# Token tower's first-layer spectral lift: spectrum regrouped per image, with matching scratch views, zeroing, evacuation into `spec` and host weight packing

A Trainium2 kernel in raw Bass, reviewed for correctness before it was run.

## The reference

~~~python
import numpy as np
import jax
import jax.numpy as jnp
def _softmax(x, axis=-1):
    return jax.nn.softmax(x, axis=axis)
def _gelu(x):
    return jax.nn.gelu(x, approximate=True)
def _silu(x):
    return jax.nn.silu(x)
def _sigmoid(x):
    return jax.nn.sigmoid(x)
def _layernorm(x, axis=-1, eps=1e-05):
    m = jnp.mean(x, axis=axis, keepdims=True)
    v = jnp.var(x, axis=axis, keepdims=True)
    return (x - m) / jnp.sqrt(v + eps)
def _scatter_add(tgt, idx, src, axis=0):
    return tgt.at[idx].add(src)
def _segment_sum(src, seg, n):
    return jax.ops.segment_sum(src, seg, n)
kernel_name = 'mk_vit_tower_d1_tok_img256_r4_7facf1'
def setup_inputs(seed: int=0):
    np.random.seed(seed)
    _w = jnp.asarray
    def _rec_inputs():
        import jax
        import jax.numpy as jnp
        _rk = jax.random.key(seed)
        x = -0.000596345 + 1.00056 * jax.random.normal(jax.random.fold_in(_rk, 1), (64, 64, 64, 3), jnp.float32)
        return x
    x = _rec_inputs()
    def _L0_tok_setup():
        import jax, jax.numpy as jnp
        import numpy as np
        M1 = 20
        M2 = 20
        def _spectral_conv(x, w):
            B, Cin, H, W = x.shape
            x_ft = jnp.fft.rfft2(x, norm='ortho')
            out = jnp.einsum('bixy,ioxy->boxy', x_ft[:, :, :M1, :M2], w.astype(x_ft.dtype))
            out_ft = jnp.zeros((B, w.shape[1], H, W // 2 + 1), dtype=x_ft.dtype)
            out_ft = out_ft.at[:, :, :M1, :M2].set(out)
            return jnp.fft.irfft2(out_ft, s=(H, W), norm='ortho')
        def _gelu(x):
            return jax.nn.gelu(x, approximate=False)
        key = jax.random.key(seed)
        ks = jax.random.split(key, 16)
        B, H, W, width = (16, 64, 64, 32)
        scale = 1.0 / (width * width)
        d = {}
        d['coords'] = jax.random.normal(ks[0], (B, H, W, 3), dtype=jnp.float32)
        d['fc0_w'] = jax.random.normal(ks[1], (3, width), dtype=jnp.float32) * 0.1
        d['fc0_b'] = jnp.zeros((width,), dtype=jnp.float32)
        for i in range(4):
            d[f'sw{i}'] = scale * jax.random.normal(ks[2 + i], (width, width, M1, M2), dtype=jnp.float32)
            d[f'cw{i}'] = jax.random.normal(ks[6 + i], (width, width), dtype=jnp.float32) * 0.1
            d[f'cb{i}'] = jnp.zeros((width,), dtype=jnp.float32)
        d['fc1_w'] = jax.random.normal(ks[10], (width, 64), dtype=jnp.float32) * 0.1
        d['fc1_b'] = jnp.zeros((64,), dtype=jnp.float32)
        d['fc2_w'] = jax.random.normal(ks[11], (64, 1), dtype=jnp.float32) * 0.1
        d['fc2_b'] = jnp.zeros((1,), dtype=jnp.float32)
        return d
    _L0_tok_all = _L0_tok_setup()
    _L0_tok_in = {k: v for k, v in _L0_tok_all.items() if k in ('fc0_w', 'fc0_b', 'sw0', 'cw0', 'cb0', 'sw1', 'cw1', 'cb1', 'sw2', 'cw2', 'cb2', 'sw3', 'cw3', 'cb3', 'fc1_w', 'fc1_b', 'fc2_w', 'fc2_b')}
    del _L0_tok_all
    def _L0_attn_setup():
        import jax, jax.numpy as jnp
        import numpy as np
        import math
        B, S, D = (4, 1024, 64)
        key = jax.random.key(seed)
        ks = jax.random.split(key, 9)
        s = 1.0 / math.sqrt(D)
        return {'src': jax.random.normal(ks[0], (B, S, D), dtype=jnp.float32), 'Wq': jax.random.normal(ks[1], (D, D), dtype=jnp.float32) * s, 'bq': jax.random.normal(ks[2], (D,), dtype=jnp.float32) * s, 'Wk': jax.random.normal(ks[3], (D, D), dtype=jnp.float32) * s, 'bk': jax.random.normal(ks[4], (D,), dtype=jnp.float32) * s, 'Wv': jax.random.normal(ks[5], (D, D), dtype=jnp.float32) * s, 'bv': jax.random.normal(ks[6], (D,), dtype=jnp.float32) * s, 'Wo': jax.random.normal(ks[7], (D, D), dtype=jnp.float32) * s, 'bo': jax.random.normal(ks[8], (D,), dtype=jnp.float32) * s}
    _L0_attn_all = _L0_attn_setup()
    _L0_attn_in = {k: v for k, v in _L0_attn_all.items() if k in ('Wq', 'bq', 'Wk', 'bk', 'Wv', 'bv', 'Wo', 'bo')}
    del _L0_attn_all
    def _L0_ffn_setup():
        import jax, jax.numpy as jnp
        import numpy as np
        B, S, H, F, E, K = (8, 1024, 64, 128, 16, 2)
        EPS = 1e-05
        key = jax.random.key(seed)
        ks = jax.random.split(key, 9)
        sc = 0.02
        return {'x': jax.random.normal(ks[0], (B, S, H), dtype=jnp.float32), 'gate_w': jax.random.normal(ks[1], (H, E), dtype=jnp.float32) * sc, 'gate_b': jnp.zeros((E,), dtype=jnp.float32), 'w1': jax.random.normal(ks[2], (E, H, F), dtype=jnp.float32) * sc, 'b1': jnp.zeros((E, F), dtype=jnp.float32), 'w2': jax.random.normal(ks[3], (E, F, H), dtype=jnp.float32) * sc, 'b2': jnp.zeros((E, H), dtype=jnp.float32), 'gamma': jnp.ones((H,), dtype=jnp.float32), 'beta': jnp.zeros((H,), dtype=jnp.float32)}
    _L0_ffn_all = _L0_ffn_setup()
    _L0_ffn_in = {k: v for k, v in _L0_ffn_all.items() if k in ('gate_w', 'gate_b', 'w1', 'b1', 'w2', 'b2', 'gamma', 'beta')}
    del _L0_ffn_all
    return {'x': x, 'L0_tok_fc0_w': _L0_tok_in['fc0_w'], 'L0_tok_fc0_b': _L0_tok_in['fc0_b'], 'L0_tok_sw0': _L0_tok_in['sw0'], 'L0_tok_cw0': _L0_tok_in['cw0'], 'L0_tok_cb0': _L0_tok_in['cb0'], 'L0_tok_sw1': _L0_tok_in['sw1'], 'L0_tok_cw1': _L0_tok_in['cw1'], 'L0_tok_cb1': _L0_tok_in['cb1'], 'L0_tok_sw2': _L0_tok_in['sw2'], 'L0_tok_cw2': _L0_tok_in['cw2'], 'L0_tok_cb2': _L0_tok_in['cb2'], 'L0_tok_sw3': _L0_tok_in['sw3'], 'L0_tok_cw3': _L0_tok_in['cw3'], 'L0_tok_cb3': _L0_tok_in['cb3'], 'L0_tok_fc1_w': _L0_tok_in['fc1_w'], 'L0_tok_fc1_b': _L0_tok_in['fc1_b'], 'L0_tok_fc2_w': _L0_tok_in['fc2_w'], 'L0_tok_fc2_b': _L0_tok_in['fc2_b'], 'L0_attn_Wq': _L0_attn_in['Wq'], 'L0_attn_bq': _L0_attn_in['bq'], 'L0_attn_Wk': _L0_attn_in['Wk'], 'L0_attn_bk': _L0_attn_in['bk'], 'L0_attn_Wv': _L0_attn_in['Wv'], 'L0_attn_bv': _L0_attn_in['bv'], 'L0_attn_Wo': _L0_attn_in['Wo'], 'L0_attn_bo': _L0_attn_in['bo'], 'L0_ffn_gate_w': _L0_ffn_in['gate_w'], 'L0_ffn_gate_b': _L0_ffn_in['gate_b'], 'L0_ffn_w1': _L0_ffn_in['w1'], 'L0_ffn_b1': _L0_ffn_in['b1'], 'L0_ffn_w2': _L0_ffn_in['w2'], 'L0_ffn_b2': _L0_ffn_in['b2'], 'L0_ffn_gamma': _L0_ffn_in['gamma'], 'L0_ffn_beta': _L0_ffn_in['beta']}
def reference(x, L0_tok_fc0_w, L0_tok_fc0_b, L0_tok_sw0, L0_tok_cw0, L0_tok_cb0, L0_tok_sw1, L0_tok_cw1, L0_tok_cb1, L0_tok_sw2, L0_tok_cw2, L0_tok_cb2, L0_tok_sw3, L0_tok_cw3, L0_tok_cb3, L0_tok_fc1_w, L0_tok_fc1_b, L0_tok_fc2_w, L0_tok_fc2_b, L0_attn_Wq, L0_attn_bq, L0_attn_Wk, L0_attn_bk, L0_attn_Wv, L0_attn_bv, L0_attn_Wo, L0_attn_bo, L0_ffn_gate_w, L0_ffn_gate_b, L0_ffn_w1, L0_ffn_b1, L0_ffn_w2, L0_ffn_b2, L0_ffn_gamma, L0_ffn_beta):
    import jax
    import jax.numpy as jnp
    def _L0_tok_ref(coords, fc0_w, fc0_b, sw0, cw0, cb0, sw1, cw1, cb1, sw2, cw2, cb2, sw3, cw3, cb3, fc1_w, fc1_b, fc2_w, fc2_b):
        import jax, jax.numpy as jnp
        import numpy as np
        M1 = 20
        M2 = 20
        def _spectral_conv(x, w):
            B, Cin, H, W = x.shape
            x_ft = jnp.fft.rfft2(x, norm='ortho')
            out = jnp.einsum('bixy,ioxy->boxy', x_ft[:, :, :M1, :M2], w.astype(x_ft.dtype))
            out_ft = jnp.zeros((B, w.shape[1], H, W // 2 + 1), dtype=x_ft.dtype)
            out_ft = out_ft.at[:, :, :M1, :M2].set(out)
            return jnp.fft.irfft2(out_ft, s=(H, W), norm='ortho')
        def _gelu(x):
            return jax.nn.gelu(x, approximate=False)
        x = coords @ fc0_w + fc0_b
        x = jnp.transpose(x, (0, 3, 1, 2))
        for sw, cw, cb in ((sw0, cw0, cb0), (sw1, cw1, cb1), (sw2, cw2, cb2), (sw3, cw3, cb3)):
            x1 = _spectral_conv(x, sw)
            x2 = jnp.einsum('bchw,oc->bohw', x, cw) + cb[None, :, None, None]
            x = _gelu(x1 + x2)
        x = jnp.transpose(x, (0, 2, 3, 1))
        x = _gelu(x @ fc1_w + fc1_b)
        return (x @ fc2_w + fc2_b)[..., 0]
    def _L0_attn_ref(src, Wq, bq, Wk, bk, Wv, bv, Wo, bo):
        import jax, jax.numpy as jnp
        import numpy as np
        import math
        B, S, D = (4, 1024, 64)
        q = src @ Wq.T + bq
        k = src @ Wk.T + bk
        v = src @ Wv.T + bv
        row_mask = (q[:, :, 0] != 0) & (k[:, :, 0] != 0)
        mask = row_mask[:, :, None]
        scale = 1.0 / math.sqrt(D)
        scores = jnp.einsum('bid,bjd->bij', q, k) * scale
        scores = jnp.where(mask, scores, jnp.float32(-1000000000.0))
        prob = jax.nn.softmax(scores, axis=-1)
        prob = jnp.where(mask, prob, 0.0)
        out = jnp.einsum('bij,bjd->bid', prob, v)
        return out @ Wo.T + bo
    def _L0_ffn_ref(x, gate_w, gate_b, w1, b1, w2, b2, gamma, beta):
        import jax, jax.numpy as jnp
        import numpy as np
        B, S, H, F, E, K = (8, 1024, 64, 128, 16, 2)
        EPS = 1e-05
        gate_logits = x @ gate_w + gate_b
        topk_vals, topk_idx = jax.lax.top_k(gate_logits, K)
        topk_w = jax.nn.softmax(topk_vals, axis=-1)
        h = jax.nn.relu(jnp.einsum('bsh,ehf->bsef', x, w1) + b1)
        expert_out = jnp.einsum('bsef,efh->bseh', h, w2) + b2
        sel = jnp.take_along_axis(expert_out, topk_idx[:, :, :, None], axis=2)
        moe = jnp.sum(topk_w[..., None] * sel, axis=2)
        y = x + moe
        mu = jnp.mean(y, axis=-1, keepdims=True)
        var = jnp.var(y, axis=-1, keepdims=True)
        return (y - mu) / jnp.sqrt(var + EPS) * gamma + beta
    h = _L0_tok_ref(x, L0_tok_fc0_w, L0_tok_fc0_b, L0_tok_sw0, L0_tok_cw0, L0_tok_cb0, L0_tok_sw1, L0_tok_cw1, L0_tok_cb1, L0_tok_sw2, L0_tok_cw2, L0_tok_cb2, L0_tok_sw3, L0_tok_cw3, L0_tok_cb3, L0_tok_fc1_w, L0_tok_fc1_b, L0_tok_fc2_w, L0_tok_fc2_b)
    h = h + _L0_attn_ref(_layernorm(h, axis=-1), L0_attn_Wq, L0_attn_bq, L0_attn_Wk, L0_attn_bk, L0_attn_Wv, L0_attn_bv, L0_attn_Wo, L0_attn_bo)
    h = h + _L0_ffn_ref(_layernorm(h, axis=-1), L0_ffn_gate_w, L0_ffn_gate_b, L0_ffn_w1, L0_ffn_b1, L0_ffn_w2, L0_ffn_b2, L0_ffn_gamma, L0_ffn_beta)
    return h
_drawn_inputs = setup_inputs
def setup_inputs(seed=0):
    import zlib
    import numpy as np
    out = dict(_drawn_inputs(seed))
    spreads = {'L0_tok_fc0_b': (0.0, 0.8),
     'L0_tok_cb0': (0.0, 0.8),
     'L0_tok_cb1': (0.0, 0.8),
     'L0_tok_cb2': (0.0, 0.8),
     'L0_tok_cb3': (0.0, 0.8),
     'L0_tok_fc1_b': (0.0, 0.751),
     'L0_ffn_gate_b': (0.0, 0.1),
     'L0_ffn_b1': (0.0, 0.8),
     'L0_ffn_b2': (0.0, 0.1),
     'L0_ffn_gamma': (1.0, 0.2),
     'L0_ffn_beta': (0.0, 0.1)}
    factors = {'L0_tok_sw0': 8.0,
     'L0_tok_sw1': 8.0,
     'L0_tok_sw2': 8.0,
     'L0_tok_sw3': 8.0,
     'L0_tok_fc2_w': 4.018,
     'L0_attn_Wq': 8.0,
     'L0_attn_bq': 8.0,
     'L0_attn_Wk': 8.0,
     'L0_attn_bk': 8.0,
     'L0_ffn_w1': 5.112,
     'L0_ffn_w2': 3.799}
    for name, (base, spread) in spreads.items():
        noise = np.random.default_rng([zlib.crc32(name.encode()), seed]).standard_normal(out[name].shape)
        drawn = base * np.exp(spread * noise) if base else spread * noise
        out[name] = jnp.asarray(drawn.astype(out[name].dtype))
    for name, factor in factors.items():
        out[name] = (out[name] * factor).astype(out[name].dtype)
    return out
~~~

## The kernel before

This version passed the check below.

Parts that the change does not touch are left out, as marked.

~~~python
import numpy as np
import concourse.bass as bass
from concourse import mybir
from contextlib import ExitStack
IMAGES, H, W, C, MODES, LAYERS = 64, 64, 64, 32, 20, 4
GROUPS = 2
GI = IMAGES // GROUPS
Q = 4
QUADS = GI // Q
WL = W // 2
KH4, KHH = 4, MODES // 4
KHP = 32
SPEC = KHH * MODES * 2
MIXN = 10
MIXS = KHH * MODES // MIXN
MF = MIXN * 2 * GI
F1F = 64
TOK, D, E, F = IMAGES * H, 64, 16, 128
CH = 1024
CT = CH // 128
HALF = 512
EXPERT_STEPS = (CH // HALF) * E
STEPS = {"pe": 13, "act": 13, "dve": 70}
PLACE = {"var1": 5, "n1": 7, "k": 8, "sub": 13, "p0": 17, "p": 18, "o": 19, "h2": 20, "var2": 25,
         "n2_hl": 29, "diff": 39, "g": 58, "var3": 65}
EPS = 1e-5
assert GROUPS <= 2
def dft_constants():
    k, w, h = np.arange(MODES), np.arange(W), np.arange(H)
    ang_w = 2 * np.pi * np.outer(w, k) / W
    ang_h = 2 * np.pi * np.outer(h, k) / H
    cw, sw, chh, shh = np.cos(ang_w), np.sin(ang_w), np.cos(ang_h), np.sin(ang_h)
    fh = np.zeros((2, H, 2, 2, KHP))
    ih = np.zeros((2, 2, KHP, 2, H))
    for a in range(2):
        fh[a, :, a, 0, :MODES], fh[a, :, a, 1, :MODES] = chh, -shh
        ih[a, 0, :MODES, a, :], ih[a, 1, :MODES, a, :] = chh.T, -shh.T
    fw = np.zeros((2, 2, WL, MODES, 2))
    iw = np.zeros((2 * MODES, 2, 2, WL))
    twice = np.where(k == 0, 1.0, 2.0)[:, None]
    for a in range(2):
        c, s = cw[a * WL:(a + 1) * WL], sw[a * WL:(a + 1) * WL]
        fw[a, 0, :, :, 0], fw[a, 1, :, :, 0] = c, s
        fw[a, 0, :, :, 1], fw[a, 1, :, :, 1] = -s, c
        iw[0::2, a, 0], iw[1::2, a, 0] = twice * c.T, -twice * s.T
        iw[0::2, a, 1], iw[1::2, a, 1] = twice * s.T, twice * c.T
    iw3 = np.concatenate([iw.reshape(40, 128)] * 3 + [np.zeros((8, 128))])
    row = np.arange(128)[:, None]
    parts = [fh.reshape(128, 128), ih.reshape(128, 128), iw3, np.eye(128), fw.reshape(128, 40), row // 40 == 2, row // 40 < 2]
    return (np.concatenate(parts, 1) * np.array([0.125] * 384 + [1.0] * 128 + [0.125] * 40 + [1.0] * 2)).astype(np.float32)
def token_tower(nc, x_rows, x_cols, dft, mix_w, conv_w, conv_b, fc0_w, fc0_spec, fc1_w, fc1_b, fc2_w, fc2_b, h_dram):
    f32, f32r = mybir.dt.float32, mybir.dt.float32r
    ALU, ACT, AX = mybir.AluOpType, mybir.ActivationFunctionType, mybir.AxisListType
    ds = bass.ds
    with ExitStack() as ctx:
        def sb(name, shape, dt=f32):
            return ctx.enter_context(nc.sbuf_tensor(name, shape, dt))
        def sem(name):
            return ctx.enter_context(nc.semaphore(name))
        stored_b = sb("stored_b", [128, GI, 1024])
        spec = sb("spec", [128, KHH * MODES, 2, GI])
        mix_slot = [sb(f"mix_slot{u}", [128, MIXN, 128]) for u in range(2)]
        stage_b = [sb(f"stage_b{u}", [128, 8, 128]) for u in range(2)]
        stage_t = sb("stage_t", [128, KHH, 3, 40], f32r)
        pix = sb("pix", [128, 8, C, 4])
        y_sb = sb("y_sb", [128, KHP, C])
        u_sb = sb("u_sb", [128, 8, C, 4])
        tt_sb = sb("tt_sb", [120, MODES, C], f32r)
        inv_w3 = sb("inv_w3", [120, 128], f32r)
        consts = sb("consts", [128, 554])
        fwd_h, inv_h, inv_w = consts[:, 0:128], consts[:, 128:256], consts[0:120, 256:384]
        in_low, in_high = consts[0:120, 552:553], consts[0:120, 553:554]
        ident, fwd_w = consts[:, 384:512], consts[:, 512:552]
        conv_sb = sb("conv_sb", [128, LAYERS, 128])
        convb_raw = sb("convb_raw", [C, LAYERS])
        convb_sb = sb("convb_sb", [C, LAYERS])
        fc1_sb = sb("fc1_sb", [128, 2, 128])
        fc1b_sb = sb("fc1b_sb", [128, 1])
        fc2_sb = sb("fc2_sb", [128, 4, 8])
        fc2b_sb = sb("fc2b_sb", [8, 1])
        h_row = sb("h_row", [8, 2, 512])
        b_last = y_sb[:, :, :].rearrange("p a b -> p (a b)")
        g_sb = sb("g_sb", [128, 2, 512])
        stage_f = [s[:, :, :].rearrange("p a b -> p (a b)") for s in stage_b]
        x_a = [s[:, 0:Q * 96] for s in stage_f]
        x_b = [s[0:97, 512:1024] for s in stage_f]
        fc0_sb = pix[0:97, :, :, :].rearrange("p a b c -> p (a b c)")
        lift_sb = u_sb[0:97, :, :, :].rearrange("p a b c -> p (a b c)")
        y_f = y_sb[:, :, :].rearrange("p a b -> p (a b)")
        yx_sb = y_f[:, 0:KHP * 3 * Q]
        sx_sb = y_f[0:97, 512:512 + 3 * 40]
        ps = ctx.enter_context(nc.psum_tensor("ps", [128, 8, 512], f32))
        x_ps, y_ps, u_ps, t_ps = ps[:, 0:2], ps[:, 2:4], ps[:, 4:6], ps[:, 6:8]
        s_ps = ps[:, 2, 0:SPEC]
        yx_ps, sx_ps = ps[:, 2, 0:Q * 96], ps[:, 3, 0:3 * 40]
        h_ps = ps[0:8, 0, :]
        ld_const = sem("ld_const")
        init_done, inv_w_cut = sem("init_done"), sem("inv_w_cut")
        ld_x = [sem(f"ld_x{u}") for u in range(2)]
        ld_mix = [sem(f"ld_mix{u}") for u in range(2)]
        pe_x, pe_bt, pe_y, pe_s = sem("pe_x"), sem("pe_bt"), sem("pe_y"), sem("pe_s")
        pe_tt, pe_u, pe_mix, pe_fc1, pe_fc2 = sem("pe_tt"), sem("pe_u"), sem("pe_mix"), sem("pe_fc1"), sem("pe_fc2")
        act_pix, act_b, act_mix, act_g = sem("act_pix"), sem("act_b"), sem("act_mix"), sem("act_g")
        dve_tt, dve_u, dve_y = sem("dve_tt"), sem("dve_u"), sem("dve_y")
        dve_s, dve_mix, dve_cb, dve_h = sem("dve_s"), sem("dve_mix"), sem("dve_cb"), sem("dve_h")
        ld_lift = sem("ld_lift")
        pe_yx, pe_sx, pe_lift, pe_b0 = sem("pe_yx"), sem("pe_sx"), sem("pe_lift"), sem("pe_b0")
        dve_yx, dve_sx, dve_lift, dve_bias, act_b0 = sem("dve_yx"), sem("dve_sx"), sem("dve_lift"), sem("dve_bias"), sem("act_b0")
        pool_b, dve_high, dve_t = sem("pool_b"), sem("dve_high"), sem("dve_t")
        st_h = [sem(f"st_h{u}") for u in range(2)]
        counted = [pe_yx, pe_sx, pe_lift, pe_b0, dve_yx, dve_sx, dve_lift, act_b0, pe_x, pe_bt, pe_y, pe_s, pe_tt, pe_u, pe_mix, pe_fc1, pe_fc2, act_pix, act_b, act_mix, act_g,
                   dve_tt, dve_u, dve_y, dve_s, dve_mix, dve_cb, dve_h, pool_b, dve_high, dve_t, *st_h]
        passed = sem("passed")
        def after(eng, s, n):
            eng.wait_ge(s, n + 1)
        block = ctx.enter_context(nc.Block())
        def image_loop(eng, body):
            body(0, None, 0, True, False)
            with eng.Fori(0, (GI - 2) // 2) as p:
                for k in range(2):
                    body(p * 2 + (1 + k), p * 2 + k, (1 + k) % 2, False, False)
            body(GI - 1, GI - 2, (GI - 1) % 2, False, True)
        NCONST = 7
        @block.sync
        def _(sp):
            for s in counted:
                sp.sem_inc(s, 1)
            for dst, src in ((consts[:, :], dft), (conv_sb[:, :, :], conv_w),
                             (convb_raw[:, :], conv_b), (fc1_sb[:, :, :], fc1_w), (fc1b_sb[:, :], fc1_b),
                             (fc2_sb[:, :, :], fc2_w), (fc2b_sb[:, :], fc2_b.to_broadcast([8, 1]))):
                sp.dma_start(dst, src).then_inc(ld_const, 16)
            def load_x(q, u, free):
                after(sp, pe_lift, free)
                sp.dma_start(x_a[u], x_rows[ds(q, 1)].rearrange("q p f -> p (q f)")).then_inc(ld_x[u], 16)
                sp.dma_start(x_b[u], x_cols[ds(q, 1)].rearrange("q p f -> p (q f)")).then_inc(ld_x[u], 16)
            def load_mix(s, u, free):
                after(sp, pe_mix, free)
                sp.dma_start(mix_slot[u][:, :, :].rearrange("p m o -> p (m o)"),
                             mix_w[ds(s, 1)].rearrange("s p f -> p (s f)")).then_inc(ld_mix[u], 16)
            with sp.Fori(0, GROUPS) as g:
                after(sp, pe_x, g * LAYERS * GI)
                after(sp, pe_bt, g * LAYERS * GI)
                q0 = g * QUADS
                load_x(q0, 0, q0)
                sp.dma_start(fc0_sb, fc0_w).then_inc(ld_lift, 16)
                sp.dma_start(lift_sb, fc0_spec).then_inc(ld_lift, 16)
                load_x(q0 + 1, 1, q0)
                with sp.Fori(0, QUADS // 2 - 1) as p:
# ... lines 149 to 156 left out
                with sp.Fori(0, GI // 2) as p:
                    for u in range(2):
                        m = g * GI + p * 2 + u
                        after(sp, dve_h, m + 1)
                        sp.dma_start(h_dram[ds(m, 1)].rearrange("m (r c) h -> (m r) (c h)", r=8),
                                     h_row[:, u, :]).then_inc(st_h[u], 16)
            for u in range(2):
                after(sp, st_h[u], 16 * IMAGES // 2)
        @block.gpsimd
        def _(gp):
            with gp.Fori(0, GROUPS) as g:
                with gp.Fori(0, LAYERS) as layer:
# ... lines 169 to 171 left out
                    def stage(i, u, reads):
# ... lines 173 to 175 left out
                        gp.tensor_copy(stage_b[u][:, :, :].rearrange("p a b -> p (a b)"),
                                       stored_b[:, ds(i, 1), :].rearrange("p a b -> p (a b)")).then_inc(pool_b, 1)
                    stage(0, 0, None)
                    stage(1, 1, None)
# ... lines 180 to 183 left out
        def _(pe):
# ... lines 185 to 189 left out
            def transpose_pixels(n):
                after(pe, act_pix, n + 1)
                for b in range(8):
                    src = pix[:, b, :, :].rearrange("p c w -> p (c w)")
                    last = pe.transpose(t_ps[:, b // 4, (b % 4) * 128:(b % 4 + 1) * 128], src, ident)
                last.then_inc(pe_bt, 1)
            def forward_h(f):
                after(pe, dve_s, f)
                for a in range(2):
                    last = mm(y_ps[:, a, :], fwd_h, a_flat[:, a, :], start=True, stop=True)
                last.then_inc(pe_y, 1)
            def forward_w(f):
                after(pe, dve_y, f + 1)
                y = y_sb[:, :, :].rearrange("p k c -> p (k c)")
                for k in range(KHH):
                    last = mm(s_ps[:, k * 40:(k + 1) * 40], y[:, k * 128:(k + 1) * 128], fwd_w, start=True, stop=True)
                last.then_inc(pe_s, 1)
            def transpose_spec(v, n_before):
                after(pe, dve_t, v + 1)
                after(pe, act_b, n_before)
                pe.sem_inc(passed, 1)
                for k in range(KHH):
                    last = pe.transpose(t_ps[0:120, k // 4, (k % 4) * 128:(k % 4 + 1) * 128],
                                        stage_t[:, k, :, :].rearrange("p a b -> p (a b)").bitcast(f32), ident)
                last.then_inc(pe_tt, 1)
            def inverse_w(v):
                after(pe, dve_tt, v + 1)
                after(pe, dve_u, v)
                t = tt_sb[:, :, :].rearrange("p k o -> p (k o)")
                mm(u_ps[:, 0, :], inv_w3[:, :], t[:, 0:512], start=True, stop=True)
                mm(u_ps[:, 1, 0:128], inv_w3[:, :], t[:, 512:640], start=True, stop=True).then_inc(pe_u, 1)
            def conv_inverse_h(layer, u, v):
                after(pe, pool_b, v + 1)
                after(pe, dve_u, v + 1)
                wc = conv_sb[:, ds(layer, 1), :].rearrange("p a b -> p (a b)")
                uf = u_sb[:, :, :, :].rearrange("p (a b) o w -> p a (b o w)", a=2)
                for a in range(2):
                    mm(x_ps[:, a, :], inv_h, uf[:, a, :], start=True, stop=False, skip_group_check=True)
                    for b in range(4):
                        last = mm(x_ps[:, a, b * 128:(b + 1) * 128], stage_b[u][:, a * 4 + b, :], wc, start=False, stop=(b == 3), skip_group_check=True)
                last.then_inc(pe_x, 1)
            def mix(g, layer):
# ... lines 232 to 237 left out
                with pe.Fori(0, MIXS // 2) as p:
                    for u, dst in ((0, (x_ps, y_ps)), (1, (t_ps, u_ps))):
                        done = gl * (MIXS // 2) + p
                        pe.wait_ge(ld_mix[u], done * 16 + 16)
                        after(pe, (dve_mix, act_mix)[u], done)
                        for m in range(MIXN):
                            src = spec[:, ds((p * 2 + u) * MIXN + m, 1), :, :].rearrange("p a r i -> p (a r i)")
                            for k in range(2):
                                o = dst[k][0:64].rearrange("p a b -> p (a b)")[:, m * 2 * GI:(m + 1) * 2 * GI]
                                last = mm(o, mix_slot[u][:, m, k * 64:(k + 1) * 64], src, start=True, stop=True)
                        last.then_inc(pe_mix, 1)
                done = (gl + 1) * (MIXS // 2)
                after(pe, dve_mix, done)
                after(pe, act_mix, done)
            with pe.Fori(0, GROUPS) as g:
                after(pe, act_b, g * LAYERS * GI)
                pe.wait_ge(ld_lift, g * 32 + 32)
                pe.sem_inc(passed, 1)
                def quad(q, loads, u):
                    pe.wait_ge(ld_x[u], loads)
                    pe.sem_inc(passed, 1)
                    mm(yx_ps, fwd_h, x_a[u], start=True, stop=True).then_inc(pe_yx, 1)
                    def fc0(b):
                        after(pe, act_b0, q * 8 + max(b - 1, 0))
                        pe.sem_inc(passed, 1)
                        mm(x_ps[:, b % 2, :], fc0_sb[:, b * 128:(b + 1) * 128], x_b[u], start=True, stop=True).then_inc(pe_b0, 1)
                    for b in range(4):
                        fc0(b)
                    after(pe, dve_yx, q + 1)
                    after(pe, dve_sx, q)
                    pe.sem_inc(passed, 1)
                    for k, kh in enumerate((8, 8, 4)):
                        last = mm(sx_ps[0:kh * 3 * Q, k * 40:(k + 1) * 40], yx_sb[:, k * 96:k * 96 + kh * 3 * Q], fwd_w,
                                  start=True, stop=True, skip_group_check=True)
                    last.then_inc(pe_sx, 1)
                    for b in range(4, 8):
                        fc0(b)
                    after(pe, dve_sx, q + 1)
                    after(pe, dve_lift, q)
                    pe.sem_inc(passed, 1)
                    for i in range(Q):
                        for k in range(KHH):
                            rows = (97, 96, 48)[k // 2]
                            o = (i % 2) * SPEC + k * 40
                            last = mm(t_ps[:, i // 2, o:o + 40], lift_sb[0:rows, ((k % 2) * Q + i) * 128:((k % 2) * Q + i + 1) * 128],
                                      sx_sb[0:rows, (k // 2) * 40:(k // 2 + 1) * 40], start=True, stop=True, skip_group_check=True)
                    last.then_inc(pe_lift, 1)
                with pe.Fori(0, QUADS // 2) as p:
                    for u in range(2):
                        quad(g * QUADS + p * 2 + u, (g * (QUADS // 2) + p) * 32 + 32, u)
                with pe.Fori(0, LAYERS - 1) as layer:
                    mix(g, layer)
                    v0, f0 = (g * LAYERS + layer) * GI, (g * (LAYERS - 1) + layer) * GI
                    transpose_spec(v0, v0)
                    inverse_w(v0)
                    def layer_pass(i, prev, u, first, last):
                        v, f = v0 + i, f0 + i
                        conv_inverse_h(layer, u, v)
                        if not last:
                            transpose_spec(v + 1, v)
                        if not first:
                            forward_w(f - 1)
                        if not last:
                            inverse_w(v + 1)
                        transpose_pixels(v)
                        forward_h(f)
                    image_loop(pe, layer_pass)
                    forward_w(f0 + GI - 1)
                mix(g, LAYERS - 1)
                v0 = (g * LAYERS + LAYERS - 1) * GI
                transpose_spec(v0, v0)
                inverse_w(v0)
                def fc1(m, c):
                    if c >= 2:
                        after(pe, act_g, m * 4 + c - 1)
                    mm(y_ps[:, c % 2, :], fc1_sb[:, c % 2, :], b_last[:, (c // 2) * 512:(c // 2 + 1) * 512],
                       start=True, stop=True).then_inc(pe_fc1, 1)
                def fc2(m, c):
                    after(pe, act_g, m * 4 + c + 1)
                    mm(h_ps, fc2_sb[:, c, :], g_sb[:, c % 2, :], start=c == 0, stop=c == 3).then_inc(pe_fc2, 1)
                def head(m, n, pixels, between):
                    after(pe, act_b, n + 1)
                    fc1(m, 0)
                    fc1(m, 1)
                    between()
                    after(pe, act_pix, pixels)
                    fc2(m, 0)
                    fc1(m, 2)
                    fc2(m, 1)
                    fc1(m, 3)
                    fc2(m, 2)
                    fc2(m, 3)
                def last_pass(i, prev, u, first, last):
                    v = v0 + i
                    after(pe, dve_h, g * GI + (0 if prev is None else prev))
                    conv_inverse_h(LAYERS - 1, u, v)
                    if not last:
                        transpose_spec(v + 1, v)
                    next_w = (lambda: None) if last else (lambda: inverse_w(v + 1))
                    if first:
                        next_w()
                    else:
                        head(g * GI + prev, v0 + prev, v + 1, next_w)
                    transpose_pixels(v)
# ... lines 342 to 346 left out
        def _(act):
            pix_f = pix[:, :, :, :].rearrange("p a c w -> p (a c w)")
            x_f = x_ps.rearrange("p a b -> p (a b)")
            t_f = t_ps.rearrange("p a b -> p (a b)")
            def to_pixels(n, func):
                after(act, pe_x, n + 1)
# ... lines 353 to 357 left out
            with act.Fori(0, GROUPS) as g:
                def stored(i):
                    return stored_b[:, ds(i, 1), :].rearrange("p a b -> p (a b)")
                with act.Fori(0, QUADS) as q:
                    for b in range(8):
                        after(act, pe_b0, (g * QUADS + q) * 8 + b + 1)
                        act.activation(stored_b[:, ds(q * Q, Q), b * 128:(b + 1) * 128],
                                       x_ps[:, b % 2, :].rearrange("p (i f) -> p i f", i=Q), ACT.Copy).then_inc(act_b0, 1)
                def mix_evac(layer):
                    with act.Fori(0, MIXS // 2) as p:
                        gl = g * LAYERS + layer
                        after(act, pe_mix, gl * MIXS + p * 2 + 2)
                        for k, src in enumerate((t_ps, u_ps)):
                            dst = spec[k * 64:(k + 1) * 64, ds((p * 2 + 1) * MIXN, MIXN), :, :].rearrange("p m r i -> p (m r i)")
                            last = act.activation(dst, src[0:64].rearrange("p a b -> p (a b)")[:, 0:MF], ACT.Copy)
                        last.then_inc(act_mix, 1)
# ... lines 374 to 381 left out
                def head(m):
                    for c in range(4):
                        after(act, pe_fc1, m * 4 + c + 1)
                        after(act, pe_fc2, m * 4 + c - 1 if c >= 2 else m * 4)
                        act.activation(g_sb[:, c % 2, :], y_ps[:, c % 2, :], ACT.Gelu, bias=fc1b_sb[:, :]).then_inc(act_g, 1)
                def last_pass(i, prev, u, first, last):
# ... lines 388 to 395 left out
        def _(dve):
            dve.memset(u_ps, 0.0).then_inc(init_done, 1)
            dve.wait_ge(ld_const, 16 * NCONST)
            dve.tensor_scalar(convb_sb[:, :], convb_raw[:, :], float(H * W) ** 0.5, None, ALU.mult).then_inc(dve_cb, 1)
            after(dve, dve_cb, 1)
            dve.wait_ge(init_done, 1)
            rounded, rest, low = (spec[0:120, 2 * k:2 * k + 2, :, :].rearrange("p a b c -> p (a b c)") for k in range(3))
            rounded = rounded.bitcast(f32r)
            dve.tensor_copy(rounded, inv_w).then_inc(inv_w_cut, 1)
# ... lines 405 to 411 left out
            def stage_spec(v, i):
                after(dve, pe_tt, v)
                src = spec[:, :, :, ds(i, 1)].rearrange("p (a k) r c -> p a (k r c)", a=KHH)
                for part in (0, 2):
                    dve.tensor_copy(stage_t[:, :, part, :], src).then_inc(dve_high, 1)
                after(dve, dve_high, 2 * v + 2)
                dve.tensor_tensor(stage_t[:, :, 1, :], src, stage_t[:, :, 0, :].bitcast(f32), ALU.subtract).then_inc(dve_t, 1)
            def copy_tt(v):
                after(dve, pe_tt, v + 1)
                after(dve, pe_u, v)
                dve.tensor_copy(tt_sb[:, :, :].rearrange("p k o -> p (k o)"),
                                t_ps[0:120].rearrange("p a b -> p (a b)")[:, 0:640]).then_inc(dve_tt, 1)
            def turn_u(v, n):
                after(dve, pe_u, v + 1)
                after(dve, pe_x, n)
                src = u_ps.rearrange("p a (k o) -> p o (a k)", o=C)
                dve.transpose(u_sb[:, :, :, :].rearrange("p b o w -> p o b w"), src).then_inc(dve_u, 1)
            def turn_y(f):
                after(dve, pe_y, f + 1)
                after(dve, pe_s, f)
                src = y_ps.rearrange("p a (b c w) -> p c (a b) w", b=4, w=4)
                dve.transpose(y_sb[:, :, :].rearrange("p k c -> p c k"), src).then_inc(dve_y, 1)
            def keep_spec(f, i):
                after(dve, pe_s, f + 1)
                dve.tensor_copy(spec[:, :, :, ds(i, 1)].rearrange("p a b c -> p (a b c)"), s_ps).then_inc(dve_s, 1)
            with dve.Fori(0, GROUPS) as g:
                dve.memset(sx_sb[96:97, :], 0.0).then_inc(dve_bias, 1)
                dve.wait_ge(dve_bias, g * 2 + 1)
                dve.memset(sx_sb[96:97, 0:1], float(H * W) ** 0.5).then_inc(dve_bias, 1)
                dve.wait_ge(dve_bias, g * 2 + 2)
                dve.sem_inc(passed, 1)
                with dve.Fori(0, QUADS) as p:
                    q = g * QUADS + p
                    after(dve, pe_yx, q + 1)
                    after(dve, pe_sx, q)
                    dve.transpose(yx_sb.rearrange("p (k m) -> p m k", k=KHP),
                                  yx_ps.rearrange("p (m w) -> p m w", w=WL)).then_inc(dve_yx, 1)
                    after(dve, pe_sx, q + 1)
                    after(dve, pe_lift, q)
                    dve.tensor_copy(sx_sb[0:96, 0:80], sx_ps[0:96, 0:80])
                    dve.tensor_copy(sx_sb[0:48, 80:120], sx_ps[0:48, 80:120]).then_inc(dve_sx, 1)
                    after(dve, pe_lift, q + 1)
                    for j in range(2):
                        last = dve.tensor_copy(
                            spec[:, :, :, ds(p * Q + j * 2, 2)].rearrange("p a b i -> p (a b) i"),
                            t_ps[:, j, 0:2 * SPEC].rearrange("p (i m) -> p m i", i=2))
                    last.then_inc(dve_lift, 1)
                def mix_evac(layer):
                    gl = g * LAYERS + layer
                    with dve.Fori(0, MIXS // 2) as p:
                        after(dve, pe_mix, gl * MIXS + p * 2 + 1)
                        for k, src in enumerate((x_ps, y_ps)):
                            dst = spec[k * 64:(k + 1) * 64, ds((p * 2) * MIXN, MIXN), :, :].rearrange("p m r i -> p (m r i)")
                            last = dve.tensor_copy(dst, src[0:64].rearrange("p a b -> p (a b)")[:, 0:MF])
                        last.then_inc(dve_mix, 1)
                    after(dve, dve_mix, (gl + 1) * (MIXS // 2))
                    mode0 = spec[0:C, 0, 0, :]
                    dve.tensor_tensor(mode0, mode0, convb_sb[:, ds(layer, 1)].to_broadcast([C, GI]), ALU.add).then_inc(dve_cb, 1)
                    after(dve, dve_cb, gl + 2)
                    after(dve, act_mix, (gl + 1) * (MIXS // 2))
                with dve.Fori(0, LAYERS - 1) as layer:
                    mix_evac(layer)
                    v0, f0 = (g * LAYERS + layer) * GI, (g * (LAYERS - 1) + layer) * GI
                    stage_spec(v0, 0)
                    copy_tt(v0)
                    turn_u(v0, v0)
                    def layer_pass(i, prev, u, first, last):
                        if not last:
                            stage_spec(v0 + i + 1, i + 1)
                            copy_tt(v0 + i + 1)
# ... lines 482 to 506 left out
def attention_and_experts(nc, h_dram, attn_w, moe_w1, moe_b1, moe_w2, moe_b2, gate_w, gate_b, selector, eye,
                          column_order, ln_gb, out):
    f32, f32r, u32 = mybir.dt.float32, mybir.dt.float32r, mybir.dt.uint32
    ALU, ACT, AX = mybir.AluOpType, mybir.ActivationFunctionType, mybir.AxisListType
    ds = bass.ds
    with ExitStack() as ctx:
        def sb(name, shape, dt=f32):
            return ctx.enter_context(nc.sbuf_tensor(name, shape, dt))
        def sem(name):
            return ctx.enter_context(nc.semaphore(name))
# ... lines 517 to 569 left out
        bank = ctx.enter_context(nc.psum_tensor("bank", [128, 8, 512], f32))
# ... lines 571 to 578 left out
        NATTN, NMOE = 4, 7
# ... lines 580 to 582 left out
        UP_BANK, GATE_BANK = (0, 1, 6), (2, 3, 7)
# ... lines 584 to 587 left out
        def _(sp):
            for s in counted:
                sp.sem_inc(s, 1)
            def load(c):
                sp.dma_start(h_in[:, :].rearrange("w (b h) -> w b h", h=H),
                             h_dram[ds(c * (CH // H), CH // H)].rearrange("b w h -> w b h")).then_inc(ld_tok, 16)
            out_rows = out.rearrange("b h w -> (b h) w").rearrange("(c t p) w -> c p t w", t=CT, p=128)
            load(0)
# ... lines 596 to 600 left out
            def store(c):
                sp.wait_ge(t_dve, STEPS["dve"] * (c + 1))
                sp.dma_start(out_rows[ds(c, 1)].rearrange("c p t w -> p (c t) w"), tok_o[:, :, :]).then_inc(st_out, 16)
            with sp.Fori(0, TOK // CH - 1) as c:
                sp.wait_ge(t_pe, c * STEPS["pe"] + 1)
# ... lines 606 to 623 left out
        def _(pe):
# ... lines 625 to 627 left out
            with pe.Fori(0, TOK // CH) as c:
                def when(s, k, total):
                    pe.wait_ge(s, c * total + k)
                nd, na, steps = STEPS["dve"], STEPS["act"], EXPERT_STEPS
                def cols(t):
                    return slice(t % 4 * 128, t % 4 * 128 + 128)
                pe.wait_ge(ld_tok, c * 16 + 16)
# ... lines 635 to 694 left out
                def up(k):
# ... lines 696 to 703 left out
                    if k >= 3:
                        pe.wait_ge(gated_done, c * steps + k - 2)
                    mm(bank[:, GATE_BANK[k % 3], :], sel[:, e, :], gate_t[:, toks], start=True, stop=True).then_inc(up_done, 1)
                def down(k):
                    half, e = k // E, k % E
# ... lines 709 to 715 left out
                    pe.wait_ge(low_done, c * steps + k + 1)
                    mm(z, w2, gated_l[k % 3][:, :], start=False, stop=e == E - 1).then_inc(down_done, 1)
                up(0)
                up(1)
# ... lines 720 to 729 left out
        def _(act):
            act.wait_ge(ld_moe, 16 * NMOE)
            with act.Fori(0, TOK // CH) as c:
# ... lines 733 to 750 left out
                when(t_dve, PLACE["sub"], nd)
                act.activation(whole(score), whole(score), ACT.Exp, scale=float(D) ** -0.5).then_inc(t_act, 1)
                when(t_pe, 7, npe)
                act.activation(whole(prob_t), two(2, 128), ACT.Copy).then_inc(t_act, 1)
# ... lines 755 to 782 left out
        def _(dve):
# ... lines 784 to 790 left out
            with dve.Fori(0, TOK // CH) as c:
                nd, npe, na, steps = STEPS["dve"], STEPS["pe"], STEPS["act"], EXPERT_STEPS
                count = [0]
                def step(ins, name=None, alone=False, settle=True):
                    count[0] += 1
                    ins.then_inc(t_dve, 1)
# ... lines 797 to 846 left out
                step(dve.tensor_tensor(logit[:, :, :], bank[:, 2, 0:CT * E].rearrange("p (t e) -> p t e", t=CT),
                                       gateb_sb[:, :].unsqueeze(1).to_broadcast([128, CT, E]), ALU.add), alone=True)
                for t in range(CT):
                    step(dve.max(top8[:, t, :], logit[:, t, :]), settle=t == CT - 1, alone=t == CT - 1)
                step(dve.tensor_tensor(row(7), top8[:, :, 1], top8[:, :, 0], ALU.subtract), "diff", alone=True)
                for t in range(CT):
                    step(dve.max_index(idx_u[:, t, :], top8[:, t, :], logit[:, t, :]), settle=t == CT - 1)
# ... lines 854 to 894 left out
def kernel(**inputs):
    import numpy as _np
    import concourse.bacc as _bacc
    from concourse import mybir as _mybir
    from concourse.bass_utils import run_bass_kernel_spmd as _run
    a = {k: _np.asarray(v) for k, v in inputs.items()}
    f = _np.float32
    tok, at, ff = "L0_tok_", "L0_attn_", "L0_ffn_"
    w4 = _np.arange(4)
    xq = a["x"].reshape(IMAGES // Q, Q, H, 2, WL, 3)
    x_rows = xq.transpose(0, 3, 2, 1, 5, 4).reshape(IMAGES // Q, 128, Q * 96)
    x_cols = _np.ones((IMAGES // Q, 97, Q * 128), f)
    x_cols[:, 0:96] = xq.transpose(0, 4, 5, 1, 3, 2).reshape(IMAGES // Q, 96, Q * 128)
    mix = _np.zeros((LAYERS, KHH, MODES, 4, C, 4, C), f)
    conv = _np.zeros((C, 4, LAYERS, C, 4), f)
    for l in range(LAYERS):
        sw = a[f"{tok}sw{l}"].reshape(C, C, KHH, 4, MODES)
        for q in range(4):
            mix[l, :, :, q, :, q, :] = sw[:, :, :, q, :].transpose(2, 3, 0, 1)
            conv[:, q, l, :, q] = a[f"{tok}cw{l}"].T
    mix = mix.reshape(LAYERS * MIXS, MIXN, 128, 128).transpose(0, 2, 1, 3).reshape(LAYERS * MIXS, 128, MIXN * 128)
    convb = _np.stack([a[f"{tok}cb{l}"] for l in range(LAYERS)], 1)
    fc0 = _np.zeros((97, 8, C, 4), f)
    for w in range(WL):
        fc0[3 * w:3 * w + 3, w // 4, :, w % 4] = a[tok + "fc0_w"]
    fc0[96] = a[tok + "fc0_b"][None, :, None]
    fc0s = _np.zeros((97, 2, Q, 4, C), f)
    for kh in range(8):
        for i in range(Q):
            r = (kh * Q + i) * 3
            fc0s[r:r + 3, kh // 4, i, kh % 4] = a[tok + "fc0_w"]
    fc0s[96, 0, :, 0] = a[tok + "fc0_b"]
    fc1 = _np.zeros((C, 4, 2, 2, F1F), f)
    for j in range(2):
        for q in range(2):
            fc1[:, 2 * j + q, j, q, :] = a[tok + "fc1_w"]
    fc1b = _np.concatenate([a[tok + "fc1_b"]] * 2).reshape(128, 1)
    fc2 = _np.zeros((2, F1F, 4, 4, 2), f)
    for q in range(2):
        for c in range(4):
            fc2[q, :, c, c, q] = a[tok + "fc2_w"][:, 0]
    def below(w, b):
        return _np.concatenate([w, b.reshape(1, -1)], 0)
    wq, bq, wk, bk = a[at + "Wq"], a[at + "bq"], a[at + "Wk"], a[at + "bk"]
    attn = _np.concatenate([below(wq.T, bq), below(wk.T, bk), below(a[at + "Wv"].T, a[at + "bv"]),
                            below(wq[0:1].T, bq[0:1]), below(wk[0:1].T, bk[0:1]),
                            below(a[at + "Wo"].T, a[at + "bo"])], 1)
    w1 = a[ff + "w1"].transpose(1, 0, 2).reshape(D, E * F)
    w2 = a[ff + "w2"].transpose(1, 0, 2).reshape(F, E * D)
    sel = _np.tile(_np.eye(E, dtype=f), (2, 1))[:, :, None].repeat(128, 2).reshape(2 * E, E * 128)
    arrays = {
        "x_rows": x_rows, "x_cols": x_cols, "dft": dft_constants(), "mix_w": mix, "conv_w": conv.reshape(128, LAYERS, 128), "conv_b": convb,
        "fc0_w": fc0.reshape(97, 1024), "fc0_spec": fc0s.reshape(97, 1024), "fc1_w": fc1.reshape(128, 2, 128), "fc1_b": fc1b, "fc2_w": fc2.reshape(128, 4, 8),
        "fc2_b": a[tok + "fc2_b"].reshape(1, 1), "attn_w": attn,
        "moe_w1": _np.concatenate([w1, w1]), "moe_b1": a[ff + "b1"].T, "moe_w2": w2,
        "moe_b2": _np.concatenate([a[ff + "b2"]] * 2), "gate_w": _np.concatenate([a[ff + "gate_w"]] * 2),
        "gate_b": a[ff + "gate_b"].reshape(1, E), "selector": sel, "eye": _np.eye(128, dtype=f),
        "column_order": _np.eye(D, dtype=f).reshape(2, 2, 4, 4, D).transpose(1, 3, 2, 0, 4).reshape(D, D),
        "ln_gb": _np.stack([a[ff + "gamma"], a[ff + "beta"]]),
    }
    nc = _bacc.Bacc("TRN2", target_bir_lowering=False, num_devices=1)
    feed, args = {}, []
    for name, v in arrays.items():
        v = _np.ascontiguousarray(v)
        feed[f"in_{name}"] = v
        args.append(nc.dram_tensor(f"in_{name}", v.shape, _mybir.dt.from_np(v.dtype), kind="ExternalInput").ap())
    out = nc.dram_tensor("out_h", (IMAGES, H, W), _mybir.dt.float32, kind="ExternalOutput").ap()
    h_dram = nc.dram_tensor("h_tokens", (IMAGES, H, W), _mybir.dt.float32, kind="Internal").ap()
    token_tower(nc, *args[:12], h_dram)
    attention_and_experts(nc, h_dram, *args[12:], out)
    r = _run(nc, [feed], core_ids=[0])
    return r.results[0]["out_h"]
~~~

## The change

The first layer's spectrum is built from the three input channels and then lifted to 32 channels. The change stacks (kh, channel) on the contraction rows and puts the four images of a quad on the moving columns. The lift becomes five 160-column matmuls instead of twenty 40-column ones, and the lift weights shrink from 1024 to 640 columns. The bias stays in row 96, now repeated once per image, and the evacuation follows the new PSUM order.

~~~diff
--- before.py
+++ after.py
@@ -84,16 +84,16 @@
         stage_f = [s[:, :, :].rearrange("p a b -> p (a b)") for s in stage_b]
         x_a = [s[:, 0:Q * 96] for s in stage_f]
         x_b = [s[0:97, 512:1024] for s in stage_f]
         fc0_sb = pix[0:97, :, :, :].rearrange("p a b c -> p (a b c)")
-        lift_sb = u_sb[0:97, :, :, :].rearrange("p a b c -> p (a b c)")
+        lift_sb = u_sb[0:97, 0:5, :, :].rearrange("p a b c -> p (a b c)")
         y_f = y_sb[:, :, :].rearrange("p a b -> p (a b)")
         yx_sb = y_f[:, 0:KHP * 3 * Q]
-        sx_sb = y_f[0:97, 512:512 + 3 * 40]
+        sx_sb = y_f[0:97, 512:512 + Q * 40]
         ps = ctx.enter_context(nc.psum_tensor("ps", [128, 8, 512], f32))
         x_ps, y_ps, u_ps, t_ps = ps[:, 0:2], ps[:, 2:4], ps[:, 4:6], ps[:, 6:8]
         s_ps = ps[:, 2, 0:SPEC]
-        yx_ps, sx_ps = ps[:, 2, 0:Q * 96], ps[:, 3, 0:3 * 40]
+        yx_ps, sx_ps = ps[:, 2, 0:Q * 96], ps[0:3 * MODES, 3, 0:Q * 40]
         h_ps = ps[0:8, 0, :]
         ld_const = sem("ld_const")
         init_done, inv_w_cut = sem("init_done"), sem("inv_w_cut")
         ld_x = [sem(f"ld_x{u}") for u in range(2)]
@@ -265,23 +265,20 @@
                         fc0(b)
                     after(pe, dve_yx, q + 1)
                     after(pe, dve_sx, q)
                     pe.sem_inc(passed, 1)
-                    for k, kh in enumerate((8, 8, 4)):
-                        last = mm(sx_ps[0:kh * 3 * Q, k * 40:(k + 1) * 40], yx_sb[:, k * 96:k * 96 + kh * 3 * Q], fwd_w,
+                    for i in range(Q):
+                        last = mm(sx_ps[:, i * 40:(i + 1) * 40], yx_sb[:, i * 96:i * 96 + 3 * MODES], fwd_w,
                                   start=True, stop=True, skip_group_check=True)
                     last.then_inc(pe_sx, 1)
                     for b in range(4, 8):
                         fc0(b)
                     after(pe, dve_sx, q + 1)
                     after(pe, dve_lift, q)
                     pe.sem_inc(passed, 1)
-                    for i in range(Q):
-                        for k in range(KHH):
-                            rows = (97, 96, 48)[k // 2]
-                            o = (i % 2) * SPEC + k * 40
-                            last = mm(t_ps[:, i // 2, o:o + 40], lift_sb[0:rows, ((k % 2) * Q + i) * 128:((k % 2) * Q + i + 1) * 128],
-                                      sx_sb[0:rows, (k // 2) * 40:(k // 2 + 1) * 40], start=True, stop=True, skip_group_check=True)
+                    for k in range(KHH):
+                        last = mm(t_ps[:, k // 3, k % 3 * 160:(k % 3 + 1) * 160], lift_sb[:, k * 128:(k + 1) * 128], sx_sb,
+                                  start=True, stop=True, skip_group_check=True)
                     last.then_inc(pe_lift, 1)
                 with pe.Fori(0, QUADS // 2) as p:
                     for u in range(2):
                         quad(g * QUADS + p * 2 + u, (g * (QUADS // 2) + p) * 32 + 32, u)
@@ -434,28 +431,28 @@
             def keep_spec(f, i):
                 after(dve, pe_s, f + 1)
                 dve.tensor_copy(spec[:, :, :, ds(i, 1)].rearrange("p a b c -> p (a b c)"), s_ps).then_inc(dve_s, 1)
             with dve.Fori(0, GROUPS) as g:
-                dve.memset(sx_sb[96:97, :], 0.0).then_inc(dve_bias, 1)
-                dve.wait_ge(dve_bias, g * 2 + 1)
-                dve.memset(sx_sb[96:97, 0:1], float(H * W) ** 0.5).then_inc(dve_bias, 1)
-                dve.wait_ge(dve_bias, g * 2 + 2)
+                for rows, cols, v in ((slice(0, 97), slice(0, Q * 40), 0.0), (slice(96, 97), slice(0, Q * 40, 40), float(H * W) ** 0.5)):
+                    dve.memset(sx_sb[rows, cols], v).then_inc(dve_bias, 1)
+                    dve.wait_ge(dve_bias, g * 2 + (1 if v == 0.0 else 2))
                 dve.sem_inc(passed, 1)
                 with dve.Fori(0, QUADS) as p:
                     q = g * QUADS + p
                     after(dve, pe_yx, q + 1)
                     after(dve, pe_sx, q)
-                    dve.transpose(yx_sb.rearrange("p (k m) -> p m k", k=KHP),
-                                  yx_ps.rearrange("p (m w) -> p m w", w=WL)).then_inc(dve_yx, 1)
+                    for i in range(Q):
+                        last = dve.transpose(yx_sb[:, i * 96:(i + 1) * 96].rearrange("p (k m) -> p m k", m=3),
+                                             yx_ps[:, i * 96:(i + 1) * 96].rearrange("p (m w) -> p m w", w=WL))
+                    last.then_inc(dve_yx, 1)
                     after(dve, pe_sx, q + 1)
                     after(dve, pe_lift, q)
-                    dve.tensor_copy(sx_sb[0:96, 0:80], sx_ps[0:96, 0:80])
-                    dve.tensor_copy(sx_sb[0:48, 80:120], sx_ps[0:48, 80:120]).then_inc(dve_sx, 1)
+                    dve.tensor_copy(sx_sb[0:3 * MODES, :], sx_ps).then_inc(dve_sx, 1)
                     after(dve, pe_lift, q + 1)
-                    for j in range(2):
+                    for k, n in ((0, 3), (3, 2)):
                         last = dve.tensor_copy(
-                            spec[:, :, :, ds(p * Q + j * 2, 2)].rearrange("p a b i -> p (a b) i"),
-                            t_ps[:, j, 0:2 * SPEC].rearrange("p (i m) -> p m i", i=2))
+                            spec[:, k * MODES:(k + n) * MODES, :, ds(p * Q, Q)].rearrange("p (a k) r i -> p a i (k r)", a=n),
+                            t_ps[:, k // 3, 0:n * 160].rearrange("p (a i m) -> p a i m", a=n, i=Q))
                     last.then_inc(dve_lift, 1)
                 def mix_evac(layer):
                     gl = g * LAYERS + layer
                     with dve.Fori(0, MIXS // 2) as p:
@@ -917,14 +914,12 @@
     fc0 = _np.zeros((97, 8, C, 4), f)
     for w in range(WL):
         fc0[3 * w:3 * w + 3, w // 4, :, w % 4] = a[tok + "fc0_w"]
     fc0[96] = a[tok + "fc0_b"][None, :, None]
-    fc0s = _np.zeros((97, 2, Q, 4, C), f)
-    for kh in range(8):
-        for i in range(Q):
-            r = (kh * Q + i) * 3
-            fc0s[r:r + 3, kh // 4, i, kh % 4] = a[tok + "fc0_w"]
-    fc0s[96, 0, :, 0] = a[tok + "fc0_b"]
+    fc0s = _np.zeros((97, KHH, 4, C), f)
+    for kh in range(MODES):
+        fc0s[3 * kh:3 * kh + 3, kh // 4, kh % 4] = a[tok + "fc0_w"]
+    fc0s[96, 0, 0] = a[tok + "fc0_b"]
     fc1 = _np.zeros((C, 4, 2, 2, F1F), f)
     for j in range(2):
         for q in range(2):
             fc1[:, 2 * j + q, j, q, :] = a[tok + "fc1_w"]
@@ -943,9 +938,9 @@
     w2 = a[ff + "w2"].transpose(1, 0, 2).reshape(F, E * D)
     sel = _np.tile(_np.eye(E, dtype=f), (2, 1))[:, :, None].repeat(128, 2).reshape(2 * E, E * 128)
     arrays = {
         "x_rows": x_rows, "x_cols": x_cols, "dft": dft_constants(), "mix_w": mix, "conv_w": conv.reshape(128, LAYERS, 128), "conv_b": convb,
-        "fc0_w": fc0.reshape(97, 1024), "fc0_spec": fc0s.reshape(97, 1024), "fc1_w": fc1.reshape(128, 2, 128), "fc1_b": fc1b, "fc2_w": fc2.reshape(128, 4, 8),
+        "fc0_w": fc0.reshape(97, 1024), "fc0_spec": fc0s.reshape(97, KHH * 128), "fc1_w": fc1.reshape(128, 2, 128), "fc1_b": fc1b, "fc2_w": fc2.reshape(128, 4, 8),
         "fc2_b": a[tok + "fc2_b"].reshape(1, 1), "attn_w": attn,
         "moe_w1": _np.concatenate([w1, w1]), "moe_b1": a[ff + "b1"].T, "moe_w2": w2,
         "moe_b2": _np.concatenate([a[ff + "b2"]] * 2), "gate_w": _np.concatenate([a[ff + "gate_w"]] * 2),
         "gate_b": a[ff + "gate_b"].reshape(1, E), "selector": sel, "eye": _np.eye(128, dtype=f),
~~~

## The check

The check is the build for the chip, then a run in the instruction-level simulator with its race detector on. The run must end, and the outputs must be finite and agree with the reference within bounds. The ways it can end:

A. it passes
B. a data race: two accesses to the same memory (SBUF, PSUM or DRAM) that nothing orders, a PSUM bank conflict among them
C. a semaphore race: a wait that different increments can meet, or an increment or clear that is not ordered with a wait and can change what the wait sees
D. deadlock or hang: instructions wait on each other for ever, whether the build finds the cycle, the simulator stops, or the run times out
E. NaN or inf turns up in an output or on the way
F. wrong values: finite, but they differ from the reference by more than the check allows
G. a read of memory that was never written or still holds another tile's data, or an access out of bounds
H. the build refuses the kernel: no space, an operand or instruction that the hardware rules do not allow, or a check of the builder such as low-precision accumulation
I. the chip stops the program with an error

## The review, before the run

Checked in order of risk.

**Layout, yx to sx.** `yx_ps` columns are i·96 + c·32 + w. Each of the four transposes takes 96 columns as m=3 by w=32. It writes `"p (k m) -> p m k", m=3`, so `yx_sb` column = i·96 + kh·3 + c. The slice `i * 96:i * 96 + 3 * MODES` is 60 columns, exactly kh 0..19. The output is [60, 40] at columns i·40 of `sx_ps`, which is [60, 160] in bank 3. This agrees.

**Lift.** `fc0s[3 * kh:3 * kh + 3, kh // 4, kh % 4]` uses the same row, 3·kh + c. Column block k yields partitions (kh%4, channel), as before. `lift_sb` is 5·32·4 = 640 columns and the DRAM array is (97, KHH·128) = (97, 640). The bias sits in row 96 at block 0, kh%4 = 0 only. `sx_sb[96]` holds 64 at columns 0, 40, 80 and 120, the real part of kw 0 for each image. That gives 64·b at mode (0,0), the same as the old code.

**PSUM extents.** k=0..2 fills bank 6 columns 0..479, and k=3,4 fills bank 7 columns 0..319. No output crosses a bank. Every matmul has `start=True, stop=True` on disjoint columns, so clearing a bank's written bits, as the Trainium skill's "PSUM — Partial Sum Buffer" describes, loses no sum.

**Evacuation.** The source is (a, i, m) with m = kw·2 + r. The destination `"p (a k) r i -> p a i (k r)"` has k stride 64 and r stride 32, so (k r) merges to 40 steps of 32. Both sides are [128, n, 4, 40]. The slices 0:60 and 60:100 cover all 100 modes. `ds(p * Q, Q)` covers the quad's four images.

**Uninitialised reads.** The lift now always contracts 97 rows, while the copy writes only rows 0..59. Rows 60..95 come from the new zero memset over rows 0..96 and all 160 columns. `yx_sb` at 0:384 does not overlap `sx_sb` at 512:672, so the zeros survive every quad. The memset repeats per group, after `y_sb` has been reused.

**The larger memset at group 1.** This place deserves the least trust: `sx_sb` lies inside `y_sb`, which is also `b_last`. The last PE reader of `b_last` is `fc1(m, 3)`, which precedes `fc2(m, 3)` in PE order. DVE's last head copy (in an omitted part) must wait for that image's final `pe_fc2` before it can release `dve_h`. The old memset already hit row 96 of these columns, and `fc1` reads all 128 rows of columns 512:1024. Against `fc1`, the added rows and columns therefore meet the same reads under the same ordering. `turn_y` and `forward_w` finished a layer earlier.

**Memset chain.** `dve_bias` rises twice per group; the waits are g·2+1 and g·2+2, as before. PE reaches rows 60..96 through `after(pe, dve_sx, q + 1)`, which follows both waits.

**Semaphore counts per quad.** `dve_yx`, `dve_sx`, `dve_lift`, `pe_sx` and `pe_lift` each still rise once. Incrementing only on the last of several DVE instructions is the existing pattern (`mix_evac`), and the queue is in order.

**Buffer reuse.** `yx_sb` is rewritten after `pe_sx` ≥ q. `sx_sb` is rewritten after `pe_lift` ≥ q. `sx_ps` is rewritten after `dve_sx` ≥ q, and `t_ps` after `dve_lift` ≥ q. `yx_ps` is rewritten after PE has already passed `dve_yx` for the previous quad. No two engines share a bank: fc0 stays in banks 0 and 1 while DVE reads 2, 3, 6 and 7.

**Operand rules.** Start partitions are 0 or 96, M=60 and K=97 are legal, and there are at most three free dimensions. The strided slice `slice(0, Q * 40, 40)` is the only new indexing form; it gives four elements and is ordinary slicing.

**Numerics.** The products are the same with added zero terms; dtype and scaling are unchanged.

Chances: A 92%, B 2%, C 0.5%, D 0.5%, E 0.5%, F 1.5%, G 0.5%, H 2%, I 0.5%.

Forecast: A.

## The result

The version passed the check.

## Which parts matter

Each of these was run through the same check:

- the change without its part at lines 269 to 283 (from `for k, kh in enumerate((8, 8, 4)):`) of the kernel before: was refused by the build ("IndexError: slice (Some(0), Some(96), None) for dimension 0 is out of range [0, 60] for [60, 160] /   line 961, in kernel: token_tower(nc, *args[:12], h_dram) /   line 183, in token_tower: @block.tensor")
- the change without its part at lines 438 to 441 (from `dve.memset(sx_sb[96:97, :], 0.0).then_inc(dve_bias, 1)`) of the kernel before: read memory that it had not written, or went out of bounds ("RuntimeError: Attempt to read data for sbuf tensor y_sb (id: 14) accessed memory that's partially uninitialized")
- the change without its part at lines 447 to 457 (from `dve.transpose(yx_sb.rearrange("p (k m) -> p m k", k=KHP),`) of the kernel before: was refused by the build ("IndexError: slice (Some(0), Some(96), None) for dimension 0 is out of range [0, 60] for [60, 160] /   line 957, in kernel: token_tower(nc, *args[:12], h_dram) /   line 392, in token_tower: @block.vector")

## Why

The version passed. The change moves the images of a quad from the contraction rows to the moving columns. Five places could have broken, and the runs with a part left out bear on them unequally.

**Rows 60..95 of the contraction.** The old lift used `rows = (97, 96, 48)[k // 2]`, so it contracted only over rows the code had written. The new lift contracts all 97 rows of `sx_sb` for every `k`, while `dve.tensor_copy(sx_sb[0:3 * MODES, :], sx_ps)` writes only rows 0..59. The weights in rows 60..95 are zero, because `fc0s` fills rows 0..59 and row 96. Those rows must still hold finite, written data.

The memset over `slice(0, 97), slice(0, Q * 40)` provides that. With the old memset of row 96 alone, the run stopped on `sbuf tensor y_sb` memory "that's partially uninitialized". That run decides this point. The old memset also set the bias for one image only, but the run stopped before that could show in the values.

The zeros last through all the quads of a group, since `yx_sb` is columns 0..383 and `sx_sb` is 512..671 of the same buffer.

**The wider memset when group 1 starts.** `sx_sb` shares storage with `b_last`. `fc1` reads `b_last` over 128 rows and, for c of 2 and 3, columns 512..1023. The PE issues `fc1(m, 3)` before `fc2(m, 3)`, and the head result depends on the latter. The old memset already wrote row 96, columns 512..631, after those reads. Against those reads, the new rows and columns need the same ordering and no more. The DVE wait itself lies in omitted lines, so the race detector's pass is the evidence that it holds.

**Column order.** Each image's transpose writes column i·96 + kh·3 + c, and the matmul takes the first 60 of the 96. Five blocks of 160 columns go to `t_ps[:, k // 3, k % 3 * 160:(k % 3 + 1) * 160]`. That is columns 0..479 of bank 6 and 0..319 of bank 7, within 512 each.

The evacuation reads (a, i, m) and writes `p a i (k r)`, both [128, n, 4, 40]. Using the old one-transpose order with the new slices would have mixed values of kh and images without a shape error (not run).

**Bias.** `slice(0, Q * 40, 40)` writes 64 at columns 0, 40, 80 and 120, one per image. Writing column 0 only would have left the spectra of three images of every quad without their bias (not run alone).

**Counts.** Each quad still raises `dve_yx`, `pe_sx`, `dve_sx`, `pe_lift` and `dve_lift` once. `dve_bias` still rises twice per group, matching the waits at g·2+1 and g·2+2.

The other two runs with a part left out were refused while the kernel was being built, because a slice of 96 rows does not fit the new `[60, 160]` view of `sx_ps`. They show that the matmuls into `sx_ps` and the copy out of it must change with the view. They say nothing about the lift matmuls, the new transposes, the evacuation order or the host packing on their own. Those rest on the full version's passing comparison and on the index arithmetic above.

## On a chip

The simulator's refusal of unwritten memory is not a chip behaviour to rely on, and the code's zero weights in rows 60..95 would protect a chip run only if those rows hold finite data, which the memset ensures. The Trainium skill's page "PSUM — Partial Sum Buffer" says that two engines in one bank and quadrant at the same time raise an error; the code keeps PE writes and reads by other engines in this phase in different banks or orders them by semaphores. Nothing shown is a run on a chip.

## The review in hindsight

The review forecast A and was right. The deciding step was the one on uninitialised reads: it saw that the lift "now always contracts 97 rows, while the copy writes only rows 0..59" and tied rows 60..95 to the new memset. The run with the old memset confirmed that the part is needed for this; the same part also sets the bias for each image.

It also picked the right place to distrust, the larger memset over storage shared with `b_last`. It closed that by comparing with the old memset and with the extent that `fc1` reads, which works for those reads even though the DVE wait lies in omitted lines.

One small gap: it did not say that the weights in rows 60..95 are zero. That explains why those rows matter only for being written and finite, and why stale finite data there would not change the result. The bank statement also left out ACT, which reads banks 0 and 1 while PE fills the other one of the two; the `act_b0` wait in `fc0` covers it.

## What to carry to other kernels

When a change widens the contraction of a matmul, list which rows of the moving operand each instruction writes, and find the write for every remaining row; zero weights do not excuse a read of memory that was never written. When a memset grows inside a buffer that other phases use under another name, list every access before and after it that the new extent touches, and find the ordering for each one that the old extent did not touch. A part left out that fails with a shape error shows only that the shapes belong together, so check the order of elements separately by index arithmetic.
